# A change to a kernel

A Trainium2 kernel in raw Bass. Each change is traced through the code before it is run; then its result is given, and at the end why.

## The inputs

From the reference program:

~~~python
kernel_name = 'mk_hybrid_d1_jaxref_r8_3eaab5'
~~~

The reference program's inputs, by name, type and shape:

~~~text
L0_attn_a_x: float32 [16, 256, 128]
L0_attn_a_w_qkv: float32 [384, 128]
L0_attn_a_w_out: float32 [128, 128]
L0_attn_b_ln_gamma: float32 [128]
L0_attn_b_ln_beta: float32 [128]
L0_attn_b_W_qkv: float32 [128, 384]
L0_attn_b_b_qkv: float32 [384]
L0_attn_b_W_proj: float32 [128, 128]
L0_attn_b_b_proj: float32 [128]
L0_ffn_cn_w1: float32 [128, 128]
L0_ffn_cn_b1: float32 [128]
L0_ffn_cn_w2: float32 [128, 64]
L0_ffn_cn_b2: float32 [64]
L0_ffn_cn_w3: float32 [64, 32]
L0_ffn_cn_b3: float32 [32]
L0_ffn_cn_w4: float32 [32, 1]
L0_ffn_cn_b4: float32 [1]
L0_ffn_gc_w1: float32 [128, 64]
L0_ffn_gc_b1: float32 [64]
L0_ffn_gc_w2: float32 [64, 32]
L0_ffn_gc_b2: float32 [32]
L0_ffn_gc_w3: float32 [32, 1]
L0_ffn_gc_b3: float32 [1]
L0_ffn_adaptive_range: float32 [1]
~~~

## The kernel

This version passes the check below. Parts that the changes do not touch are left out, as marked.

~~~python
from contextlib import ExitStack
import numpy as np
import concourse.bass as bass
from concourse import mybir
from concourse.alu_op_type import AluOpType as ALU
ACT = mybir.ActivationFunctionType
F32 = mybir.dt.float32
F32R = mybir.dt.float32r
BF16 = mybir.dt.bfloat16
AX = mybir.AxisListType.X
NB, T, D = 16, 256, 128
P = 128
NT = NB * T // P
H, DH = 16, 8
G, HG = 4, 4
GW = HG * DH
SL = 3 * GW
VB = 48
EPS = 1e-5
NEG = -1e30
# ... lines 21 to 26 stand in the diff
    eng.wait_ge(sem, value)
def over_batches(eng, body):
    for b in (0, 1):
        body(b, b % 2, b, 2)
    with eng.Fori(1, NB // 2 - 1) as it:
        body(2 * it, 0, 2, 2)
        body(2 * it + 1, 1, 2, 2)
    for b in (NB - 2, NB - 1):
        body(b, b % 2, 2, NB - 1 - b)
def build(nc, x, w_qkv, w_out, ln_gamma, ln_beta, W_qkv, b_qkv, W_proj, b_proj,
          cn_w1, cn_b1, cn_w2, cn_b2, cn_w3, cn_b3, cn_w4, cn_b4,
          gc_w1, gc_b1, gc_w2, gc_b2, gc_w3, gc_b3, adaptive_range, out):
    with ExitStack() as ctx:
        def sb(name, shape, dt=F32):
# ... lines 41 to 46 stand in the diff
        S["causal_qk"] = sb("causal_qk", [P, 2, P], BF16)
        S["causal_kq"] = sb("causal_kq", [P, 2, P], BF16)
        S["head_rows"] = sb("head_rows", [P, HG])
# ... lines 50 to 56 left out
        S["bproj"] = sb("bproj", [P, D])
        S["gamma"] = sb("gamma", [P, 1])
        S["beta"] = sb("beta", [P, 1])
# ... lines 60 to 66 stand in the diff
        S["cb3"] = sb("cb3", [P, 1])
        S["cb4"] = sb("cb4", [P, 1])
        S["g1"] = sb("g1", [P, D // 2])
        S["g2"] = sb("g2", [D // 2, D // 4])
        S["g3"] = sb("g3", [D // 4, P])
        S["g3c"] = sb("g3c", [D // 4, 1])
        S["gb1"] = sb("gb1", [D // 2, 1])
# ... lines 74 to 83 stand in the diff
        attention(nc, S, "a")
        feed_forward(nc, S, "f", None)
        attention(nc, S, "b")
        feed_forward(nc, S, "s", out)
def setup(nc, S, x, w_qkv, w_out, ln_gamma, ln_beta, W_qkv, b_qkv, W_proj, b_proj,
          cn_w1, cn_b1, cn_w2, cn_b2, cn_w3, cn_b3, cn_w4, cn_b4,
          gc_w1, gc_b1, gc_w2, gc_b2, gc_w3, gc_b3, adaptive_range):
    with ExitStack() as ctx:
        wa = ctx.enter_context(nc.sbuf_tensor("set_wa", [P, 3, D], F32))
        woa = ctx.enter_context(nc.sbuf_tensor("set_woa", [P, D], F32))
        woap = ctx.enter_context(nc.sbuf_tensor("woap", [P, D], F32))
# ... lines 95 to 102 stand in the diff
        x_in, w_in = sem("x_in"), sem("w_in")
        zeroed, shaped, made = sem("zeroed"), sem("shaped"), sem("made")
        permuted, turned = sem("permuted"), sem("turned")
        ctx.enter_context(nc.allow_non_contiguous_dma(reason="a few hundred bias values, once"))
        block = ctx.enter_context(nc.Block())
        X = S["X"]
        tiles = x.rearrange("b (t p) d -> p (b t) d", p=P)
        loads = [
            (wa[:], w_qkv.rearrange("(t p) c -> p t c", p=P)), (woa[:], w_out), (wb[:], W_qkv),
            (S["gamma"][:], ln_gamma.unsqueeze(1)), (S["beta"][:], ln_beta.unsqueeze(1)),
            (S["bproj"][:], b_proj.partition_broadcast(P)),
            (S["w1"][:], cn_w1), (S["w2"][:], cn_w2), (S["g1"][:], gc_w1), (S["g2"][:], gc_w2),
            (S["cb1"][:], cn_b1.unsqueeze(1)), (S["gb1"][:], gc_b1.unsqueeze(1)), (S["gb2"][:], gc_b2.unsqueeze(1)),
            (S["g3c"][:], gc_w3), (S["cb4"][:], cn_b4.partition_broadcast(P)),
            (S["gb3"][:], gc_b3.partition_broadcast(P)), (S["ar"][:], adaptive_range.partition_broadcast(P)),
# ... lines 118 to 136 left out
        def _(sp):
            for n in range(4):
                sp.dma_start(X[:, 8 * n:8 * n + 8, :], tiles[:, 8 * n:8 * n + 8, :]).then_inc(x_in, 16)
            for dst, src in loads[::2]:
                sp.dma_start(dst, src).then_inc(w_in, 16)
            sp.wait_ge(zeroed, 1)
            for dst, src in after_zero:
                sp.dma_start(dst, src).then_inc(w_in, 16)
            sp.wait_ge(x_in, 64)
        @block.scalar
        def _(act):
            for dst, src in loads[1::2]:
                act.dma_start(dst, src).then_inc(w_in, 16)
        @block.gpsimd
        def _(pool):
            g = nc.gpsimd
            g.memset(S["w3"][:], 0.0).then_inc(zeroed, 1)
            g.memset(S["ident"][:], 0.0)
# ... lines 155 to 164 stand in the diff
            g.affine_select(out=mask[:, 0, :], in_=mask[:, 0, :], compare_op=ALU.is_ge, fill=NEG,
                            base=0, pattern=[[-1, P]], channel_multiplier=1)
            g.affine_select(out=mask[:, 1, :], in_=mask[:, 1, :], compare_op=ALU.is_ge, fill=NEG,
# ... lines 168 to 188 stand in the diff
        def _(dve):
            v = nc.vector
            dve.wait_ge(w_in, 16 * NLOAD)
            dve.wait_ge(shaped, 2)
# ... lines 193 to 195 left out
            last.then_inc(permuted, 1)
            v.tensor_reduce(S["head_rows"][:], band[:], AX, ALU.add)
# ... lines 198 to 207 stand in the diff
            for n in range(2):
                v.tensor_copy(S["wqkb"][:, n, :, :].rearrange("p g (s r) -> p g s r", s=3), slots(wb[:, n * D:(n + 1) * D]))
            v.tensor_copy(S["wvb"][:].rearrange("p (w n r) -> p w n r", w=2, n=2),
                          wb[:, 2 * D:3 * D].rearrange("p (n w r) -> p w n r", n=2, w=2))
            dve.wait_ge(turned, 1)
            for n in range(2):
                v.tensor_copy(S["wqka"][:, n, :, :].rearrange("p g (s r) -> p g s r", s=3), slots(ps[:, 0, n * D:(n + 1) * D]))
            v.tensor_copy(S["wva"][:].rearrange("p (w n r) -> p w n r", w=2, n=2),
                          ps[:, 0, 2 * D:3 * D].rearrange("p (n w r) -> p w n r", n=2, w=2))
            v.tensor_copy(S["woa"][:], ps[:, 1, 0:D]).then_inc(made, 1)
            dve.wait_ge(made, 1)
        @block.tensor
        def _(pe):
            pe.wait_ge(w_in, 16 * NLOAD)
            pe.wait_ge(shaped, 2)
            for n in range(3):
                nc.tensor.transpose(ps[:, 0, n * D:(n + 1) * D], wa[:, n, :], S["ident"][:])
            pe.wait_ge(permuted, 1)
            nc.tensor.transpose(ps[:, 1, 0:D], woap[:], S["ident"][:]).then_inc(turned, 1)
def attention(nc, S, ph):
    causal = ph == "a"
    scale = float(np.float32(1) / np.sqrt(DH).astype(np.float32)) if causal else float(DH ** -0.5)
    PW = 384 if causal else 512
    X, ident = S["X"], S["ident"]
    wqk, wv, wo = S["wqk" + ph], S["wv" + ph], S["wo" + ph]
    with ExitStack() as ctx:
        def sb(name, shape, dt=F32):
            return ctx.enter_context(nc.sbuf_tensor(name + "_" + ph, shape, dt))
        def sem(name):
            return ctx.enter_context(nc.semaphore(name + "_" + ph))
        stats = sb("stats", [P, 2, 6])
        mv = sb("mv", [P, 2, 2])
        veps = sb("veps", [P, 2])
        rstd = sb("rstd", [P, 2])
        centred = sb("centred", [P, 2, D])
        xn0 = sb("xn0", [P, 2, D])
        xn = sb("xn", [P, 2, D])
# ... lines 245 to 251 left out
        os_ = sb("os", [P, 2 * T])
        rec = sb("rec", [P, 4 * 2 * HG])
        y = sb("y", [P, 2, D])
        yT = sb("yT", [P, T])
        ps = ctx.enter_context(nc.psum_tensor("ps_" + ph, [P, 8, 512], F32))
        ST = [ps[:, n, :] for n in range(2)]
        MX = [ps[:, 2 + n, :] for n in range(2)]
        O, GEN, TR, TAIL = (ps[:, n, :] for n in range(4, 8))
        xt, vg, gen, mt, mx, st, pv, ot, yt, pj = (sem(n) for n in (
            "xt_b", "vg_b", "gen_u", "mt_u", "mx_h", "st_h", "pv_u", "ot_b", "yt_b", "pj_b"))
        mrow, hi, kmr2, ex, osb, xnt, ytc = (sem(n) for n in ("mrow_u", "hi_u", "km2_u", "ex_h", "osb_b", "xnt_b", "ytc_b"))
        lo, red, mr, yn, res, vxr, lnr = (sem(n) for n in (
            "lo_u", "red_h", "mr_u", "yn_b", "res_b", "vx_b", "ln_b"))
# ... lines 265 to 270 stand in the diff
        @block.gpsimd
        def _(pool):
# ... lines 273 to 279 left out
            def norm(b, k):
                n, final = NORMS * b + k, k == NORMS - 1
                pool.wait_ge(vepsr, n + 1)
                nc.gpsimd.tensor_tensor(rstd[:], veps[:], S["minus_half"][:, 0:2], ALU.pow)
                src = xn0[:] if k else X[:, bass.ds(2 * b, 2), :]
                mean = mv[:, :, 0].unsqueeze(2).broadcast_to([P, 2, D])
                nc.gpsimd.tensor_tensor(centred[:], src, mean, ALU.subtract).then_inc(rsq, 1)
                pool.wait_ge(rsq, n + 1)
                if final:
                    wait(pool, xt, b)
                nc.gpsimd.tensor_tensor((xn if final else xn0)[:], centred[:], rstd[:].unsqueeze(2).broadcast_to([P, 2, D]),
                                        ALU.mult).then_inc(lnr if final else xn0r, 1)
            def mask_k(b, g):
                pool.wait_ge(lo, 4 * b + g + 1)
                nc.gpsimd.tensor_tensor(km[0:SL, g, 0:2, :], qk[0:SL, g, 1, :].bitcast(F32).unsqueeze(1).broadcast_to([SL, 2, T]),
# ... lines 295 to 303 stand in the diff
                    if ahead or g < 1:
# ... lines 305 to 322 stand in the diff
            def diagonal(bank):
                return bank.rearrange("p (n a k) -> p n a k", n=2, a=2)[:, :, 0, :]
            def turn_x(b):
                wait(pe, lnr, b + 1)
                wait(pe, res, b - 2)
                wait(pe, vxr, b)
                for t in range(2):
                    last = t_.transpose(TAIL[:, t * P:(t + 1) * P], xn[:, t, :], ident[:])
                last.then_inc(xt, 1)
            def make_v(b, par):
                wait(pe, xnt, b + 1)
                wait(pe, ytc, b - 1)
                for t in range(2):
                    last = t_.matmul(TAIL[:, t * P:(t + 1) * P], xnT[:, par, t * P:(t + 1) * P], wv[:], start=True, stop=True)
# ... lines 337 to 401 left out
            def turn_o(b, has_x):
                wait(pe, osb, b + 1)
                wait(pe, res, b)
# ... lines 405 to 470 left out
        def _(act):
            a = nc.scalar
            def copy_xT(b, par):
                act.wait_ge(xt, b + 1)
                if causal:
                    a.activation(xnT[:, par, :], TAIL[:, 0:T], ACT.Identity).then_inc(xnt, 1)
                else:
                    a.activation(xnT[:, par, :], TAIL[:, 0:T], ACT.Identity, bias=S["beta"][:],
                                 scale=S["gamma"][:]).then_inc(xnt, 1)
            def high_parts(b, g):
                act.wait_ge(gen, 4 * b + g + 1)
                if causal:
                    a.activation(qk[0:SL, g, :, :].rearrange("p n t -> p (n t)"), GEN[0:SL, :], ACT.Identity).then_inc(hi, 1)
                else:
                    for n in range(2):
                        last = a.activation(qk[0:SL, g, n, :], GEN[0:SL, n * T:(n + 1) * T], ACT.Identity,
                                            bias=S["bqk"][0:SL, n, g:g + 1])
                    last.then_inc(hi, 1)
            def mask_k(b, g):
                act.wait_ge(lo, 4 * b + g + 1)
                for i in (2, 3):
                    last = a.activation(km[0:SL, g, i, :], qk[0:SL, g, 1, :].bitcast(F32), ACT.Copy,
                                        scale=S["head_rows"][0:SL, i:i + 1])
                last.then_inc(kmr2, 1)
            def max_row(b, g):
                act.wait_ge(mt, 4 * b + g + 1)
                a.activation(qk[SL:P, g, 0, :], TR[SL:P, 0:T], ACT.Identity).then_inc(mrow, 1)
            def exponentials(b, g, i):
                act.wait_ge(st, 16 * b + 4 * g + i + 1)
                a.activation(probs[:, g % 2, i, 0:PW], ST[i % 2][:, 0:PW], ACT.Exp, scale=scale).then_inc(ex, 1)
            def copy_o(b):
                act.wait_ge(pv, 4 * b + 4)
                wait(act, ot, b)
                a.activation(os_[:], O, ACT.Identity).then_inc(osb, 1)
            def copy_yT(b):
                act.wait_ge(yt, b + 1)
                wait(act, pj, b)
                a.activation(yT[:], TAIL[:, 0:T], ACT.Identity).then_inc(ytc, 1)
# ... lines 509 to 540 left out
        def _(dve):
            v = nc.vector
            def source(b, k, t):
                return xn0[:, t, :] if k else X[:, bass.ds(2 * b + t, 1), :].rearrange("p a d -> p (a d)")
            def norm_sums(b, k):
                if k:
                    dve.wait_ge(xn0r, b + 1)
                else:
                    wait(dve, lnr, b)
                for t in range(2):
                    last = v.bn_stats(stats[:, t, :], source(b, k, t))
                last.then_inc(ln_step, 1)
            def norm_moments(b, k):
                for t in range(2):
                    last = v.bn_aggr(mv[:, t, :], stats[:, t, :])
                last.then_inc(ln_step, 1)
                dve.wait_ge(ln_step, 2 * (NORMS * b + k) + 2)
                v.tensor_scalar(veps[:], mv[:, :, 1], EPS, None, ALU.add).then_inc(vepsr, 1)
            def layernorm(b):
                for k in range(NORMS):
                    norm_sums(b, k)
                    dve.wait_ge(ln_step, 2 * (NORMS * b + k) + 1)
# ... lines 563 to 585 left out
            def maxima(b, g, heads):
                for i in heads:
# ... lines 588 to 591 left out
                    else:
                        v.reduce_max(rmax[:, g % 2, i, 0:2], MX[i % 2].rearrange("p (n k) -> p n k", k=T), AX).then_inc(red, 1)
            def spread_maxima(b, g):
# ... lines 595 to 601 left out
                v.tensor_scalar(o, r[:, :, 0:2].rearrange("p i t -> p t i"), -1.0, None, ALU.mult).then_inc(mr, 1)
            def normalise(b):
# ... lines 604 to 606 left out
                if causal:
# ... lines 608 to 614 left out
                wait(dve, yt, b)
                v.tensor_tensor(y[:].rearrange("p t (n d) -> p (t n) d", d=DH), o[:, :, 0:DH],
# ... lines 617 to 624 stand in the diff
                    (b2, g2), (b3, g3) = ((b + (g + n) // G, (g + n) % G) for n in (2, 3))
                    if behind == 2 and g == 0:
                        add_residual(b - 2)
                    if more or g < 2:
                        maxima(b2, g2, (0, 1))
                    if more or g < 1:
                        low_parts(b3, g3)
                    if behind and g == 1:
# ... lines 633 to 644 stand in the diff
                        spread_maxima(b2, g2)
            for g in range(G):
                v.tensor_copy(km[SL:P, g, :, :], S["max_row"][SL:P, :].unsqueeze(2).broadcast_to([P - SL, HG, T]))
# ... lines 648 to 655 left out
            maxima(0, 1, range(HG))
            spread_maxima(0, 1)
# ... lines 658 to 667 stand in the diff
    with ExitStack() as ctx:
        def sb(name, shape, dt=F32):
# ... lines 670 to 741 stand in the diff
                if j % 2 == 0:
                    wait(pe, g2a, n // 2 - 1)
                r = 64 * (j % 2)
                m_.matmul(H2[j // 2][r:r + 64, :], S["w2"][:], h1[:, j % 2, :], start=True, stop=True).then_inc(h2m, 1)
            def layer3(k, n):
                pe.wait_ge(g2a, 2 * k + n + 1)
                wait(pe, g3a, k)
                m_.matmul(H3[64 * n:64 * n + 64, :], S["w3"][:], h2[:, n, :], start=True, stop=True).then_inc(h3m, 1)
# ... lines 750 to 763 stand in the diff
                    layer3(k - 1, 1)
                layer1(k, 1)
# ... lines 766 to 819 stand in the diff
                wait(act, h2m, n - 1)
                a.activation(h1[:, j % 2, :], H1[j % 2], ACT.Gelu, bias=S["cb1"][:]).then_inc(g1a, 1)
            def gelu2(k, n):
                act.wait_ge(h2m, HB * k + 2 * n + 2)
                wait(act, h3m, 2 * k + n - 1)
                a.activation(h2[:, n, :], H2[n], ACT.Gelu, bias=S["cb2"][:]).then_inc(g2a, 1)
            def gelu3(k):
                act.wait_ge(h3m, 2 * k + 2)
                wait(act, h4m, k)
# ... lines 829 to 836 stand in the diff
                    gelu2(k - 1, 1)
                    gelu3(k - 1)
# ... lines 839 to 946 stand in the diff
          "L0_ffn_cn_w1", "L0_ffn_cn_b1", "L0_ffn_cn_w2", "L0_ffn_cn_b2", "L0_ffn_cn_w3", "L0_ffn_cn_b3",
          "L0_ffn_cn_w4", "L0_ffn_cn_b4", "L0_ffn_gc_w1", "L0_ffn_gc_b1", "L0_ffn_gc_w2", "L0_ffn_gc_b2",
# ... lines 949 to 964 left out
~~~

## The check

Each version is built for the chip and then run in the instruction-level simulator with its race detector on. The run must end, and the outputs must be finite and agree with the reference within bounds. A version can fail by a data race, a semaphore race, a deadlock, NaN or inf, wrong values, a read of memory that it has not written, or a refusal by the build. The simulator fills memory that was never written with NaN and refuses most reads of bytes that still belong to an earlier tile.

## Change 1, to the kernel above

~~~diff
--- before.py
+++ after.py
@@ -21,6 +21,7 @@
 CH = 512
 NCH = NB * T // CH
 CYCLES = 3
+SIGNS = (1.0, -1.0, 1.0)
 def wait(eng, sem, value):
     if isinstance(value, int) and value <= 0:
         return
@@ -41,6 +42,7 @@
             return ctx.enter_context(nc.sbuf_tensor(name, shape, dt))
         S = {}
         S["X"] = sb("X", [P, NT, D])
+        S["N"] = sb("N", [P, NT, D])
         S["ident"] = sb("ident", [P, P])
         S["minus_half"] = sb("minus_half", [P, 4])
         S["ident_h"] = sb("ident_h", [P, P], BF16)
@@ -60,7 +62,7 @@
         S["w1"] = sb("w1", [P, D])
         S["w2"] = sb("w2", [P, D // 2])
         S["w3"] = sb("w3", [P, D // 2])
-        S["w4"] = sb("w4", [P, P])
+        S["w4"] = sb("w4", [P, 4])
         S["w4c"] = sb("w4c", [P, 1])
         S["cb1"] = sb("cb1", [P, 1])
         S["cb2"] = sb("cb2", [P, 1])
@@ -74,10 +76,8 @@
         S["gb2"] = sb("gb2", [D // 4, 1])
         S["gb3"] = sb("gb3", [P, 1])
         S["ar"] = sb("ar", [P, 1])
-        S["ar3"] = sb("ar3", [P, 1])
+        S["ar3"] = sb("ar3", [P, 3])
         S["ar7"] = sb("ar7", [P, 1])
-        S["twist"] = sb("twist", [P, P])
-        S["pick"] = sb("pick", [P, 4, P], F32R)
         setup(nc, S, x, w_qkv, w_out, ln_gamma, ln_beta, W_qkv, b_qkv, W_proj, b_proj,
               cn_w1, cn_b1, cn_w2, cn_b2, cn_w3, cn_b3, cn_w4, cn_b4,
               gc_w1, gc_b1, gc_w2, gc_b2, gc_w3, gc_b3, adaptive_range)
@@ -95,8 +95,7 @@
         wb = ctx.enter_context(nc.sbuf_tensor("set_wb", [P, 3 * D], F32))
         band = ctx.enter_context(nc.sbuf_tensor("band", [P, HG, 4], F32))
         mask = ctx.enter_context(nc.sbuf_tensor("mask", [P, 2, P], F32))
-        pickf = ctx.enter_context(nc.sbuf_tensor("pickf", [P, 4, P], F32))
-        blocks = ctx.enter_context(nc.sbuf_tensor("blocks", [P, 4, GW], F32))
+        blocks = ctx.enter_context(nc.sbuf_tensor("blocks", [P, 4], F32))
         ps = ctx.enter_context(nc.psum_tensor("ps_setup", [P, 2, 512], F32))
         def sem(name):
             return ctx.enter_context(nc.semaphore("set_" + name))
@@ -155,10 +154,8 @@
             g.memset(mask[:], 0.0)
             g.memset(band[:], 1.0)
             g.memset(S["max_row"][:], 0.0)
-            g.memset(pickf[:], 0.0)
             g.memset(blocks[:], 1.0)
-            g.memset(S["minus_half"][:], -0.5)
-            g.memset(S["twist"][:], 0.0).then_inc(zeroed, 1)
+            g.memset(S["minus_half"][:], -0.5).then_inc(zeroed, 1)
             pool.wait_ge(zeroed, 2)
             g.affine_select(out=S["ident"][:], in_=S["ident"][:], compare_op=ALU.not_equal, fill=1.0,
                             base=0, pattern=[[-1, P]], channel_multiplier=1)
@@ -168,21 +165,15 @@
                             base=0, pattern=[[1, P]], channel_multiplier=-1)
             g.affine_select(out=S["max_row"][:], in_=S["max_row"][:], compare_op=ALU.not_equal, fill=1.0,
                             base=-SL, pattern=[[-DH, HG]], channel_multiplier=1)
-            g.affine_select(out=pickf[:], in_=pickf[:], compare_op=ALU.not_equal, fill=1.0,
-                            base=0, pattern=[[-32, 4], [0, P]], channel_multiplier=1)
-            for c0, shift, sign in ((0, 64, 1.0), (32, 64, -1.0), (64, -64, -1.0), (96, -64, 1.0)):
-                g.affine_select(out=S["twist"][:, c0:c0 + 32], in_=S["twist"][:, c0:c0 + 32],
-                                compare_op=ALU.not_equal, fill=sign, base=-(c0 + shift),
-                                pattern=[[-1, 32]], channel_multiplier=1)
             g.affine_select(out=band[:], in_=band[:], compare_op=ALU.is_ge, fill=0.0,
                             base=0, pattern=[[-DH, HG], [-GW, 4]], channel_multiplier=1)
             g.affine_select(out=blocks[:], in_=blocks[:], compare_op=ALU.is_ge, fill=0.0,
-                            base=0, pattern=[[-GW, 4], [0, GW]], channel_multiplier=1).then_inc(shaped, 1)
+                            base=0, pattern=[[-GW, 4]], channel_multiplier=1).then_inc(shaped, 1)
             pool.wait_ge(shaped, 1)
             g.affine_select(out=band[:], in_=band[:], compare_op=ALU.is_ge, fill=0.0,
                             base=DH - 1, pattern=[[DH, HG], [GW, 4]], channel_multiplier=-1)
             g.affine_select(out=blocks[:], in_=blocks[:], compare_op=ALU.is_ge, fill=0.0,
-                            base=GW - 1, pattern=[[GW, 4], [0, GW]], channel_multiplier=-1).then_inc(shaped, 1)
+                            base=GW - 1, pattern=[[GW, 4]], channel_multiplier=-1).then_inc(shaped, 1)
         def slots(v):
             return v.rearrange("p (g r) -> p g r", r=GW).unsqueeze(2).broadcast_to([v.shape[0], G, 3, GW])
         @block.vector
@@ -198,10 +189,10 @@
             v.tensor_copy(S["ident_h"][:], S["ident"][:])
             v.tensor_copy(S["causal_qk"][:], mask[:, 0, :].unsqueeze(1).broadcast_to([P, 2, P]))
             v.tensor_copy(S["causal_kq"][:], mask[:, 1, :].unsqueeze(1).broadcast_to([P, 2, P]))
-            v.tensor_copy(S["pick"][:], pickf[:])
-            v.tensor_scalar(S["w4"][:], blocks[:].rearrange("p j c -> p (j c)"), S["w4c"][:], None, ALU.mult)
+            v.tensor_scalar(S["w4"][:], blocks[:], S["w4c"][:], None, ALU.mult)
             v.tensor_copy(S["g3"][:], S["g3c"][:].broadcast_to([D // 4, P]))
-            v.tensor_scalar(S["ar3"][:], S["ar"][:], 0.3, None, ALU.mult)
+            for n, sign in enumerate(SIGNS):
+                v.tensor_scalar(S["ar3"][:, n:n + 1], S["ar"][:], 0.3 * sign, None, ALU.mult)
             v.tensor_scalar(S["ar7"][:], S["ar"][:], 0.7, None, ALU.mult)
             v.tensor_scalar(S["cb4"][:], S["cb4"][:], 0.5, None, ALU.mult)
             v.tensor_scalar(S["gb3"][:], S["gb3"][:], 0.5, None, ALU.mult)
@@ -265,6 +256,13 @@
         ln_step, max_step, rec_step = sem("ln_step"), sem("max_step"), sem("rec_step")
         vepsr, xn0r = sem("veps_n"), sem("xn0_b")
         filled, rsq, kmr = sem("filled"), sem("rsqrt_n"), sem("km_u")
+        ostats = sb("ostats", [P, 2, 6])
+        omv = sb("omv", [P, 2, 2, 2])
+        oveps = sb("oveps", [P, 2, 2])
+        orstd = sb("orstd", [P, 2, 2])
+        ocentred = sb("ocentred", [P, 2, 2, D])
+        out_step, ovepsr = sem("out_step"), sem("oveps_b")
+        orsq, onr, biased = sem("orsqrt_b"), sem("out_norm_b"), sem("biased_b")
         NORMS = 1 if causal else 2
         REC_STEPS = 1 if causal else 2
         block = ctx.enter_context(nc.Block())
@@ -295,9 +293,17 @@
                                         S["head_rows"][0:SL, 0:2].unsqueeze(2).broadcast_to([SL, 2, T]),
                                         ALU.mult).then_inc(kmr, 1)
             def add_bias(b):
-                pool.wait_ge(res, b + 1)
+                pool.wait_ge(rsq, NORMS * b + 1)
                 t = X[:, bass.ds(2 * b, 2), :]
-                nc.gpsimd.tensor_tensor(t, t, S["bproj"][:].unsqueeze(1).broadcast_to([P, 2, D]), ALU.add)
+                nc.gpsimd.tensor_tensor(t, t, S["bproj"][:].unsqueeze(1).broadcast_to([P, 2, D]), ALU.add).then_inc(biased, 1)
+            def out_norm(b, par):
+                pool.wait_ge(ovepsr, b + 1)
+                nc.gpsimd.tensor_tensor(orstd[:, par, :], oveps[:, par, :], S["minus_half"][:, 0:2], ALU.pow)
+                mean = omv[:, par, :, 0].unsqueeze(2).broadcast_to([P, 2, D])
+                nc.gpsimd.tensor_tensor(ocentred[:, par], X[:, bass.ds(2 * b, 2), :], mean, ALU.subtract).then_inc(orsq, 1)
+                pool.wait_ge(orsq, b + 1)
+                nc.gpsimd.tensor_tensor(S["N"][:, bass.ds(2 * b, 2), :], ocentred[:, par],
+                                        orstd[:, par, :].unsqueeze(2).broadcast_to([P, 2, D]), ALU.mult).then_inc(onr, 1)
             def batch(b, par, behind, ahead):
                 for g in range(G):
                     b3, g3 = b + (g + 3) // G, (g + 3) % G
@@ -305,18 +311,22 @@
                         mask_k(b3, g3)
                     if ahead == 2 and g >= G - 1 - NORMS and g < G - 1:
                         norm(b + 2, g - (G - 1 - NORMS))
-                    if behind == 2 and g == 0 and not causal:
-                        add_bias(b - 2)
+                    if ahead == 2 and g == 2 and not causal:
+                        add_bias(b + 2)
+                    if behind == 2 and g == (1 if causal else 3):
+                        out_norm(b - 2, par)
             for k in range(NORMS):
                 norm(0, k)
             for g in range(3):
                 mask_k(0, g)
             for k in range(NORMS):
                 norm(1, k)
+            if not causal:
+                add_bias(0)
+                add_bias(1)
             over_batches(pool, batch)
-            if not causal:
-                add_bias(NB - 2)
-                add_bias(NB - 1)
+            out_norm(NB - 2, 0)
+            out_norm(NB - 1, 1)
         @block.tensor
         def _(pe):
             t_ = nc.tensor
@@ -617,8 +627,21 @@
                                 rec[:].unsqueeze(2).broadcast_to([P, 4 * 2 * HG, DH]), ALU.mult).then_inc(yn, 1)
             def add_residual(b):
                 dve.wait_ge(pj, b + 1)
+                if not causal:
+                    dve.wait_ge(biased, b + 1)
                 t = X[:, bass.ds(2 * b, 2), :]
                 v.tensor_tensor(t, TAIL[:, 0:T].rearrange("p (t d) -> p t d", t=2), t, ALU.add).then_inc(res, 1)
+            def out_sums(b):
+                dve.wait_ge(res, b + 1)
+                for t in range(2):
+                    last = v.bn_stats(ostats[:, t, :], X[:, bass.ds(2 * b + t, 1), :].rearrange("p a d -> p (a d)"))
+                last.then_inc(out_step, 1)
+            def out_moments(b, par):
+                for t in range(2):
+                    last = v.bn_aggr(omv[:, par, t, :], ostats[:, t, :])
+                last.then_inc(out_step, 1)
+                dve.wait_ge(out_step, 2 * b + 2)
+                v.tensor_scalar(oveps[:, par, :], omv[:, par, :, 1], EPS, None, ALU.add).then_inc(ovepsr, 1)
             def batch(b, par, behind, ahead):
                 more = ahead > 0
                 for g in range(G):
@@ -633,12 +656,18 @@
                         normalise(b - 1)
                     if more and g == 3:
                         copy_v(b + 1, 1 - par)
+                    if behind == 2 and g == 0:
+                        out_sums(b - 2)
+                        dve.wait_ge(out_step, 2 * b - 3)
+                        wait(dve, onr, b - 2)
                     norm = {3 - NORMS: 0, 2: NORMS - 1}.get(g) if ahead == 2 else None
                     if norm is not None:
                         norm_sums(b + 2, norm)
                         dve.wait_ge(ln_step, 2 * (NORMS * (b + 2) + norm) + 1)
                     if more or g < 2:
                         maxima(b2, g2, (2, 3))
+                    if behind == 2 and g == 0:
+                        out_moments(b - 2, par)
                     if norm is not None:
                         norm_moments(b + 2, norm)
                     if more or g < 2:
@@ -658,10 +687,16 @@
             layernorm(1)
             over_batches(dve, batch)
             add_residual(NB - 2)
+            out_sums(NB - 2)
             normalise(NB - 1)
+            dve.wait_ge(out_step, 2 * NB - 3)
+            out_moments(NB - 2, 0)
             add_residual(NB - 1)
+            out_sums(NB - 1)
+            dve.wait_ge(out_step, 2 * NB - 1)
+            out_moments(NB - 1, 1)
 def feed_forward(nc, S, ph, out):
-    X, ident = S["X"], S["ident"]
+    X, N, ident = S["X"], S["N"], S["ident"]
     TT = CH // P
     HB = NCH // 2
     STEPS = 2 * CYCLES
@@ -670,72 +705,63 @@
             return ctx.enter_context(nc.sbuf_tensor(name + "_" + ph, shape, dt))
         def sem(name):
             return ctx.enter_context(nc.semaphore(name + "_" + ph))
-        o = sb("o", [P, NCH, CH])
-        t = sb("t", [P, NCH, CH])
-        xn = sb("xn", [P, 2, TT, D])
-        stats = sb("stats", [P, TT, 6])
-        mv = sb("mv", [P, 2, TT, 2])
-        veps = sb("veps", [P, 2, TT])
-        rstd = sb("rstd", [P, 2, TT])
+        O1 = sb("O1", [P, NT, D])
+        before, after = (N, O1, N), (O1, N, X)
+        oT = sb("oT", [P, 2, HB, CH])
+        prod = sb("prod", [P, 2, TT, D])
         sums = sb("sums", [P, NB])
-        gh1 = sb("gh1", [D // 2, NB])
-        gh2 = sb("gh2", [D // 4, NB])
-        gate = sb("gate", [P, NB])
-        offs = sb("offs", [P, NB])
-        off = sb("off", [P, 2, 2])
+        gh1 = sb("gh1", [D // 2, NB // 2])
+        gh2 = sb("gh2", [D // 4, NB // 2])
+        gate = sb("gate", [P, 2, NB // 2])
+        offs = sb("offs", [P, 2, NB // 2])
+        off = sb("off", [P, 2, TT * HB, 3])
         h1 = sb("h1", [P, 2, CH])
         h2 = sb("h2", [P, 2, CH])
         h3 = sb("h3", [P, CH])
-        th = sb("th", [P, CH])
-        c = sb("c", [P, CH])
-        chigh = sb("chigh", [P, CH], F32R)
-        clow = sb("clow", [P, CH], F32R)
-        z_o = sb("z_o", [P, 2, CH])
-        z_t = sb("z_t", [P, 2, CH])
+        th = sb("th", [P, TT * HB])
+        cm = sb("cm", [P, TT * HB, 3])
+        c = sb("c", [P, 2, TT * HB, 3])
         ps = ctx.enter_context(nc.psum_tensor("ps_" + ph, [P, 8, CH], F32))
-        H1, H2, BC = [ps[:, n, :] for n in (0, 1)], [ps[:, n, :] for n in (2, 3)], [ps[:, n, :] for n in (4, 5)]
+        H1, H2, TU = [ps[:, n, :] for n in (0, 1)], [ps[:, n, :] for n in (2, 3)], [ps[:, n, :] for n in (4, 5)]
         H3, H4 = ps[:, 6, :], ps[:, 7, :]
-        lnr, ln_step, xt, ocp, tw, tcp = (sem(n) for n in ("ln_c", "ln_step", "xt_c", "o_c", "tw_c", "t_c"))
-        gmm, gact, goff, off_step = (sem(n) for n in ("gate_mm", "gate_act", "offsets", "off_step"))
-        h1m, h2m, h3m, h4m, bcm = (sem(n) for n in ("h1m", "h2m", "h3m", "h4m", "bcm"))
-        g1a, g2a, g3a, tha = (sem(n) for n in ("g1a", "g2a", "g3a", "tha"))
-        c_step, cr, zr, odone = (sem(n) for n in ("c_step", "c_ready", "z_ready", "o_done"))
-        tdone, fin, xdone = sem("t_done"), sem("fin"), sem("x_done")
-        vepsr, rsq = sem("veps_c"), sem("rsqrt_c")
-        stored = sem("stored")
+        turned, gmm, h1m, h2m, h3m, h4m = (sem(n) for n in ("turned", "gate_mm", "h1m", "h2m", "h3m", "h4m"))
+        copied, gact, g1a, g2a, g3a, tha = (sem(n) for n in ("copied", "gate_act", "g1a", "g2a", "g3a", "tha"))
+        goff, off_step, c_step, cr = (sem(n) for n in ("offsets", "off_step", "c_step", "c_ready"))
+        prod_step, updated = sem("prod_step"), sem("updated")
+        based, stored = sem("based"), sem("stored")
         block = ctx.enter_context(nc.Block())
-        def over_chunks(eng, body):
-            for i in range(2):
-                body(i, i % 2)
-            with eng.Fori(1, NCH // 2) as it:
-                body(2 * it, 0)
-                body(2 * it + 1, 1)
+        def tiles_of(buffer, k, j):
+            n = TT * (HB * (k % 2) + j)
+            return buffer[:, n:n + TT, :]
         @block.tensor
         def _(pe):
             m_ = nc.tensor
-            def turn(i, par):
-                wait(pe, lnr, i + 1)
-                wait(pe, ocp, i - 1)
-                for n in range(TT):
-                    last = m_.transpose(H1[par][:, n * P:(n + 1) * P], xn[:, par, n, :], ident[:])
-                last.then_inc(xt, 1)
-                wait(pe, ocp, i + 1)
-                wait(pe, tcp, i - 1)
-                m_.matmul(H2[par], S["twist"][:], o[:, bass.ds(i, 1), :].rearrange("p a n -> p (a n)"),
-                          start=True, stop=True).then_inc(tw, 1)
-            over_chunks(pe, turn)
-            m_.matmul(H3[0:D // 2, 0:NB], S["g1"][:], sums[:], start=True, stop=True).then_inc(gmm, 1)
-            pe.wait_ge(gact, 1)
-            m_.matmul(H3[0:D // 4, 0:NB], S["g2"][:], gh1[:], start=True, stop=True).then_inc(gmm, 1)
-            pe.wait_ge(gact, 2)
-            m_.matmul(H3[:, 0:NB], S["g3"][:], gh2[:], start=True, stop=True).then_inc(gmm, 1)
-            pe.wait_ge(gact, 3)
-            pe.wait_ge(tcp, NCH)
+            def turn(k, j):
+                n = HB * k + j
+                wait(pe, updated, HB * (k - 2) + j + 1 if k >= 2 else 0)
+                wait(pe, copied, n - 1)
+                src = tiles_of(before[k // 2], k, j)
+                for q in range(TT):
+                    last = m_.transpose(TU[n % 2][:, q * P:(q + 1) * P], src[:, q, :], ident[:])
+                last.then_inc(turned, 1)
+            def gate_layer(blk, layer):
+                cols = NB // 2
+                if layer == 0:
+                    pe.wait_ge(copied, HB * (blk + 1))
+                    wait(pe, tha, blk)
+                    m_.matmul(H4[0:D // 2, 0:cols], S["g1"][:], sums[:, cols * blk:cols * (blk + 1)], start=True,
+                              stop=True).then_inc(gmm, 1)
+                elif layer == 1:
+                    pe.wait_ge(gact, 3 * blk + 1)
+                    m_.matmul(H4[0:D // 4, 0:cols], S["g2"][:], gh1[:], start=True, stop=True).then_inc(gmm, 1)
+                else:
+                    pe.wait_ge(gact, 3 * blk + 2)
+                    m_.matmul(H4[:, 0:cols], S["g3"][:], gh2[:], start=True, stop=True).then_inc(gmm, 1)
             def layer1(k, j):
                 n = HB * k + j
-                wait(pe, odone, HB * (k - 2) + j + 1 if k >= 2 else 0)
+                pe.wait_ge(copied, n + 1)
                 wait(pe, g1a, n - 1)
-                m_.matmul(H1[j % 2], S["w1"][:], o[:, HB * (k % 2) + j, :], start=True, stop=True).then_inc(h1m, 1)
+                m_.matmul(H1[j % 2], S["w1"][:], oT[:, k % 2, j, :], start=True, stop=True).then_inc(h1m, 1)
             def layer2(k, j):
                 n = HB * k + j
                 pe.wait_ge(g1a, n + 1)
@@ -750,14 +776,13 @@
             def layer4(k):
                 pe.wait_ge(g3a, k + 1)
                 wait(pe, tha, k)
-                m_.matmul(H4, S["w4"][:], h3[:], start=True, stop=True).then_inc(h4m, 1)
-            def spread(k, j):
-                n = HB * k + j
-                if j == 0:
-                    pe.wait_ge(cr, k + 1)
-                wait(pe, zr, n - 1)
-                m_.matmul(BC[j % 2], S["pick"][:, j, :], chigh[:], start=True, stop=False)
-                m_.matmul(BC[j % 2], S["pick"][:, j, :], clow[:], start=False, stop=True).then_inc(bcm, 1)
+                if k < 2:
+                    pe.wait_ge(gact, 3 * (k + 1))
+                for q in range(TT):
+                    last = m_.matmul(H4[:, HB * q:HB * (q + 1)], h3[:, q * P:(q + 1) * P], S["w4"][:], start=True, stop=True)
+                last.then_inc(h4m, 1)
+            for j in range(HB):
+                turn(0, j)
             for k in range(STEPS):
                 layer1(k, 0)
                 if k:
@@ -766,54 +791,50 @@
                 if k:
                     layer4(k - 1)
                 layer2(k, 0)
+                if k < 2:
+                    gate_layer(k, 0)
                 layer1(k, 2)
-                if k:
-                    spread(k - 1, 0)
                 layer2(k, 1)
+                if k < 2:
+                    gate_layer(k, 1)
                 layer1(k, 3)
-                if k:
-                    spread(k - 1, 1)
+                if k < STEPS - 1:
+                    turn(k + 1, 0)
                 layer2(k, 2)
-                if k:
-                    spread(k - 1, 2)
+                if k < 2:
+                    gate_layer(k, 2)
+                if k < STEPS - 1:
+                    turn(k + 1, 1)
                 layer3(k, 0)
                 layer2(k, 3)
-                if k:
-                    spread(k - 1, 3)
-            k = STEPS - 1
-            layer3(k, 1)
-            layer4(k)
-            pe.wait_ge(g1a, HB * STEPS)
-            def turn_back(n):
-                pe.wait_ge(odone, HB * (STEPS - 2) + n + 1)
-                wait(pe, xdone, n - 1)
-                for q in range(TT):
-                    last = m_.transpose(H1[n % 2][:, q * P:(q + 1) * P], o[:, n, q * P:(q + 1) * P], ident[:])
-                last.then_inc(fin, 1)
-            for j in range(HB):
-                turn_back(j)
-                spread(k, j)
-            for j in range(HB):
-                turn_back(HB + j)
+                if k < STEPS - 1:
+                    turn(k + 1, 2)
+                    turn(k + 1, 3)
+            layer3(STEPS - 1, 1)
+            layer4(STEPS - 1)
         @block.scalar
         def _(act):
             a = nc.scalar
-            def copies(i, par):
-                act.wait_ge(xt, i + 1)
-                for n in range(2):
-                    last = a.activation(o[:, bass.ds(i, 1), n * T:(n + 1) * T].rearrange("p a n -> p (a n)"),
-                                        H1[par][:, n * T:(n + 1) * T], ACT.Identity,
-                                        accum_out=sums[:, bass.ds(2 * i + n, 1)])
-                last.then_inc(ocp, 1)
-                act.wait_ge(tw, i + 1)
-                a.activation(t[:, bass.ds(i, 1), :].rearrange("p a n -> p (a n)"), H2[par], ACT.Identity).then_inc(tcp, 1)
-            over_chunks(act, copies)
-            act.wait_ge(gmm, 1)
-            a.activation(gh1[:], H3[0:D // 2, 0:NB], ACT.Gelu, bias=S["gb1"][:], scale=1.0 / T).then_inc(gact, 1)
-            act.wait_ge(gmm, 2)
-            a.activation(gh2[:], H3[0:D // 4, 0:NB], ACT.Gelu, bias=S["gb2"][:]).then_inc(gact, 1)
-            act.wait_ge(gmm, 3)
-            a.activation(gate[:], H3[:, 0:NB], ACT.Tanh, bias=S["gb3"][:], scale=0.5).then_inc(gact, 1)
+            def copy(k, j):
+                n = HB * k + j
+                act.wait_ge(turned, n + 1)
+                wait(act, h1m, HB * (k - 2) + j + 1 if k >= 2 else 0)
+                if k < 2:
+                    for m in range(2):
+                        last = a.activation(oT[:, k % 2, j, m * T:(m + 1) * T], TU[n % 2][:, m * T:(m + 1) * T],
+                                            ACT.Identity, accum_out=sums[:, 2 * n + m:2 * n + m + 1])
+                else:
+                    last = a.activation(oT[:, k % 2, j, :], TU[n % 2], ACT.Identity)
+                last.then_inc(copied, 1)
+            def gate_activation(blk, layer):
+                cols = NB // 2
+                act.wait_ge(gmm, 3 * blk + layer + 1)
+                if layer == 0:
+                    a.activation(gh1[:], H4[0:D // 2, 0:cols], ACT.Gelu, bias=S["gb1"][:], scale=1.0 / T).then_inc(gact, 1)
+                elif layer == 1:
+                    a.activation(gh2[:], H4[0:D // 4, 0:cols], ACT.Gelu, bias=S["gb2"][:]).then_inc(gact, 1)
+                else:
+                    a.activation(gate[:, blk, :], H4[:, 0:cols], ACT.Tanh, bias=S["gb3"][:], scale=0.5).then_inc(gact, 1)
             def gelu1(k, j):
                 n = HB * k + j
                 act.wait_ge(h1m, n + 1)
@@ -829,8 +850,10 @@
                 a.activation(h3[:], H3, ACT.Gelu, bias=S["cb3"][:]).then_inc(g3a, 1)
             def tanh(k):
                 act.wait_ge(h4m, k + 1)
-                wait(act, cr, k)
-                a.activation(th[:], H4, ACT.Tanh, bias=S["cb4"][:], scale=0.5).then_inc(tha, 1)
+                wait(act, c_step, k)
+                a.activation(th[:], H4[:, 0:TT * HB], ACT.Tanh, bias=S["cb4"][:], scale=0.5).then_inc(tha, 1)
+            for j in range(HB):
+                copy(0, j)
             for k in range(STEPS):
                 gelu1(k, 0)
                 if k:
@@ -839,108 +862,91 @@
                 gelu1(k, 1)
                 if k:
                     tanh(k - 1)
+                if k < 2:
+                    gate_activation(k, 0)
                 gelu1(k, 2)
+                if k < 2:
+                    gate_activation(k, 1)
                 gelu1(k, 3)
+                if k < 2:
+                    gate_activation(k, 2)
+                if k < STEPS - 1:
+                    copy(k + 1, 0)
                 gelu2(k, 0)
-            k = STEPS - 1
-            gelu2(k, 1)
-            gelu3(k)
-            tanh(k)
+                if k < STEPS - 1:
+                    for j in range(1, HB):
+                        copy(k + 1, j)
+            gelu2(STEPS - 1, 1)
+            gelu3(STEPS - 1)
+            tanh(STEPS - 1)
         @block.vector
         def _(dve):
             v = nc.vector
-            def source(i, n):
-                return X[:, bass.ds(TT * i + n, 1), :].rearrange("p a d -> p (a d)")
-            def norm_sums(i):
-                for n in range(TT):
-                    last = v.bn_stats(stats[:, n, :], source(i, n))
-                last.then_inc(ln_step, 1)
-            def norm_moments(i, par):
-                for n in range(TT):
-                    last = v.bn_aggr(mv[:, par, n, :], stats[:, n, :])
-                last.then_inc(ln_step, 1)
-                dve.wait_ge(ln_step, 2 * i + 2)
-                v.tensor_scalar(veps[:, par, :], mv[:, par, :, 1], EPS, None, ALU.add).then_inc(vepsr, 1)
-            def norm_apply(i, par):
-                dve.wait_ge(rsq, i + 1)
-                wait(dve, xt, i - 1)
-                for n in range(TT):
-                    last = v.tensor_scalar(xn[:, par, n, :], source(i, n), mv[:, par, n, 0:1], rstd[:, par, n:n + 1],
-                                           ALU.subtract, ALU.mult)
-                last.then_inc(lnr, 1)
-            def norm(i, par):
-                norm_sums(i)
-                dve.wait_ge(ln_step, 2 * i + 1)
-                if not (isinstance(i, int) and i == 0):
-                    norm_apply(i - 1, 1 - par)
-                norm_moments(i, par)
-            over_chunks(dve, norm)
-            norm_apply(NCH - 1, 1)
-            dve.wait_ge(gact, 3)
-            v.tensor_scalar(offs[:], gate[:], S["ar7"][:], 0.1, ALU.mult, ALU.add).then_inc(off_step, 1)
-            dve.wait_ge(off_step, 1)
-            for j in range(HB):
-                r = slice(32 * j, 32 * j + 32)
-                last = v.tensor_copy(off[r, :, :], offs[r, :].rearrange("p (a j h) -> p a j h", a=2, j=HB)[:, :, j, :])
-            last.then_inc(goff, 1)
-            dve.wait_ge(goff, 1)
+            def offsets(blk):
+                dve.wait_ge(gact, 3 * (blk + 1))
+                v.tensor_scalar(offs[:, blk, :], gate[:, blk, :], S["ar7"][:], 0.1, ALU.mult, ALU.add).then_inc(off_step, 1)
+                dve.wait_ge(off_step, blk + 1)
+                batch_of = offs[:, blk, :].rearrange("p (j h) -> p h j", h=2).unsqueeze(2).broadcast_to([P, 2, TT // 2, HB])
+                for n, sign in enumerate(SIGNS):
+                    last = v.tensor_scalar(off[:, blk, :, n].rearrange("p (h l j) -> p h l j", h=2, j=HB), batch_of,
+                                           sign, None, ALU.mult)
+                last.then_inc(goff, 1)
             def coupling(k):
                 dve.wait_ge(tha, k + 1)
-                for n in range(2):
-                    last = v.tensor_scalar(c[:, n * T:(n + 1) * T], th[:, n * T:(n + 1) * T], S["ar3"][:],
-                                           off[:, k % 2, n:n + 1], ALU.mult, ALU.add)
-                last.then_inc(c_step, 1)
-                dve.wait_ge(c_step, 2 * k + 1)
-                wait(dve, bcm, HB * k)
-                v.tensor_copy(chigh[:], c[:]).then_inc(c_step, 1)
-                dve.wait_ge(c_step, 2 * k + 2)
-                v.tensor_tensor(clow[:], c[:], chigh[:].bitcast(F32), ALU.subtract).then_inc(cr, 1)
+                v.tensor_tensor(cm[:], th[:].unsqueeze(2).broadcast_to([P, TT * HB, 3]),
+                                S["ar3"][:].unsqueeze(1).broadcast_to([P, TT * HB, 3]), ALU.mult).then_inc(c_step, 1)
+                dve.wait_ge(c_step, k + 1)
+                if k < 2:
+                    dve.wait_ge(goff, k + 1)
+                v.tensor_tensor(c[:, k % 2], cm[:], off[:, k % 2], ALU.add).then_inc(cr, 1)
             def update(k, j):
-                n, q = HB * k + j, HB * (k % 2) + j
-                again = k < STEPS - 2
-                dve.wait_ge(bcm, n + 1)
-                wait(dve, tdone, HB * (k - 2) + j + 1 if k >= 2 else 0)
-                z = v.tensor_tensor(z_t[:, j % 2, :], BC[j % 2], t[:, q, :], ALU.mult)
-                if again:
-                    wait(dve, tdone, n - 1)
-                    z = v.tensor_tensor(z_o[:, j % 2, :], BC[j % 2], o[:, q, :], ALU.mult)
-                z.then_inc(zr, 1)
-                dve.wait_ge(zr, n + 1)
-                v.tensor_tensor(o[:, q, :], o[:, q, :], z_t[:, j % 2, :], ALU.add).then_inc(odone, 1)
-            dve.wait_ge(tcp, NCH)
-            for k in range(1, STEPS):
-                coupling(k - 1)
-                for j in range(HB):
-                    update(k - 1, j)
-            def add(n):
-                dve.wait_ge(fin, n + 1)
-                x = X[:, TT * n:TT * (n + 1), :].rearrange("p a d -> p (a d)")
-                v.tensor_tensor(x, H1[n % 2], x, ALU.add).then_inc(xdone, 1)
-            k = STEPS - 1
-            coupling(k)
-            for j in range(HB):
-                add(j)
-                update(k, j)
-            for j in range(HB):
-                add(HB + j)
+                n = HB * k + j
+                src = tiles_of(before[k // 2], k, j)
+                cj = c[:, k % 2].rearrange("p (q j) s -> p q j s", j=HB)[:, :, j, :]
+                if j == 0:
+                    dve.wait_ge(cr, k + 1)
+                for half in range(2):
+                    this, other = slice(64 * half, 64 * half + 64), slice(64 - 64 * half, 128 - 64 * half)
+                    last = v.tensor_tensor(prod[:, j % 2, :, this].rearrange("p q (s r) -> p q s r", s=2),
+                                           src[:, :, other].rearrange("p q (s r) -> p q s r", s=2),
+                                           cj[:, :, half:half + 2].unsqueeze(3).broadcast_to([P, TT, 2, D // 4]), ALU.mult)
+                last.then_inc(prod_step, 1)
+            def finish(k, j):
+                n = HB * k + j
+                dst = tiles_of(after[k // 2], k, j)
+                dve.wait_ge(prod_step, n + 1)
+                if k // 2 == CYCLES - 1:
+                    dve.wait_ge(based, n - HB * (STEPS - 2) + 1)
+                    base = dst
+                else:
+                    base = tiles_of(before[k // 2], k, j)
+                v.tensor_tensor(dst, base, prod[:, j % 2], ALU.add).then_inc(updated, 1)
+            for k in range(STEPS):
+                if k < 2:
+                    offsets(k)
+                coupling(k)
+                update(k, 0)
+                for j in range(1, HB):
+                    if k * HB + j >= 2:
+                        dve.wait_ge(updated, HB * k + j - 1)
+                    update(k, j)
+                    finish(k, j - 1)
+                finish(k, HB - 1)
         @block.gpsimd
         def _(pool):
-            def inverse_root(i, par):
-                pool.wait_ge(vepsr, i + 1)
-                nc.gpsimd.tensor_tensor(rstd[:, par, :], veps[:, par, :], S["minus_half"][:, 0:TT], ALU.pow).then_inc(rsq, 1)
-            over_chunks(pool, inverse_root)
-            for k in range(STEPS - 2):
+            for k in (STEPS - 2, STEPS - 1):
                 for j in range(HB):
-                    q = HB * (k % 2) + j
-                    pool.wait_ge(zr, HB * k + j + 1)
-                    nc.gpsimd.tensor_tensor(t[:, q, :], t[:, q, :], z_o[:, j % 2, :], ALU.subtract).then_inc(tdone, 1)
+                    pool.wait_ge(updated, HB * (k - 2) + j + 1)
+                    x = tiles_of(X, k, j)
+                    nc.gpsimd.tensor_tensor(x, x, tiles_of(before[CYCLES - 1], k, j), ALU.add).then_inc(based, 1)
         if out is not None:
             tiles = out.rearrange("b (t p) d -> p (b t) d", p=P)
             @block.sync
             def _(sp):
-                for n in range(NCH):
-                    sp.wait_ge(xdone, n + 1)
-                    sp.dma_start(tiles[:, TT * n:TT * (n + 1), :], X[:, TT * n:TT * (n + 1), :]).then_inc(stored, 16)
+                for k in (STEPS - 2, STEPS - 1):
+                    for j in range(HB):
+                        sp.wait_ge(updated, HB * k + j + 1)
+                        sp.dma_start(tiles_of(tiles, k, j), tiles_of(X, k, j)).then_inc(stored, 16)
                 sp.wait_ge(stored, 16 * NCH)
 INPUTS = ["L0_attn_a_x", "L0_attn_a_w_qkv", "L0_attn_a_w_out", "L0_attn_b_ln_gamma", "L0_attn_b_ln_beta",
           "L0_attn_b_W_qkv", "L0_attn_b_b_qkv", "L0_attn_b_W_proj", "L0_attn_b_b_proj",
~~~

### Trace

1. Hunks in order. `SIGNS` is added. `S["N"]` is added, `S["w4"]` shrinks to [P,4], `ar3` grows to [P,3], and `twist` and `pick` go. In setup, `pickf` goes, `blocks` becomes [P,4], and the `zeroed` increment moves to the `minus_half` memset. Attention gains `ostats, omv, oveps, orstd, ocentred` and semaphores `out_step, ovepsr, orsq, onr, biased`; `add_bias` moves ahead of the residual; pool gets `out_norm`, DVE gets `out_sums/out_moments`. Feed-forward is rewritten: state stays in token layout (`N`, `O1`, `X`), PE turns it into `TU` (banks 4,5), ACT copies to `oT`, the gate goes through H4 (bank 7), layer 4 is token-major, and DVE updates.

2. Setup. `zeroed` is 1 from `w3` and 2 from the last memset; `pool.wait_ge(zeroed, 2)` still holds. `w4` = `blocks` × `w4c`: block j is 1 for GW·j ≤ p < GW·j+32. `blocks` is complete at `shaped` 2, which DVE waits on. `ar3[:, n]` reads `S["ar"]` under `w_in`. In-place `cb4` is old code. This closes.

3. Space. Removed from `S` per partition: w4 512→16, twist 512, pick 2048; added N, 32·128·4 = 16384. Feed-forward removes o and t (16384 each), xn 4096, th, c, chigh, clow 2048 each, z_o and z_t 4096 each, about 53 KiB. It adds O1 16384, oT 2·4·512·4 = 16384, prod 4096, about 37 KiB. Attention adds ocentred 2048 plus small tiles on top of N. Feed-forward nets about flat. Attention with X and N at 32 KiB has qk at 8 KiB and km at 16 KiB visible in use; the total cannot be formed, but growth there is about 16 KiB.

4. Does attention b's `add_bias(b)` race the norm's reads of X? It waits `rsq` ≥ 2b+1: `rsq` follows the `centred` subtract of k=0, the pool's read of X. DVE's `bn_stats` of X for k=0 preceded `vepsr`, which preceded that subtract. With k=1, source is `xn0`. Both reads are closed. For batches 0 and 1 the calls come after norm(1,·), and for b+2 at g==2 after norm k=0 at g=1. `rsq` reaches 2(b+2)+1 at g=1. The order of `biased` increments is 0,1,2,…, all pool.

5. Does anything else read X for b before residual? In phase a there is no bias. `add_residual` waits `pj` and `biased` ≥ b+1. It runs at b+2, while `biased` for b is done at b-2's iteration. No deadlock.

6. `out_norm(b-2, par)` at g=1 (causal) or 3: waits `ovepsr` ≥ b-1, from `out_moments(b-2)` on DVE at g=0. DVE's `out_moments` at batch b g=0 needs `wait(dve, onr, b - 2)`: onr for batches 0..b-3 done. At b=2 the value is 0. At b=3 it needs onr ≥ 1: out_norm(0), issued in pool batch 2 at g=1 or 3. In pool batch 2, before g=3 (phase b): mask_k(b3,g3) waits `lo`, which DVE issues in earlier steps: pool g=3 of batch 2 masks (3,2), whose low_parts DVE issues at batch 2 g=3. DVE at batch 3 g=0 has issued that already. Norm(4,0), norm(4,1) at pool g=1,2 need vepsr from DVE at batch 2 g=1,2. add_bias(4) is after. Order is satisfied. Does DVE between wait on pool's later work? DVE batch 2 g=2 norm_sums(4,1) waits `xn0r`, from norm(4,0) at pool g=1. Fine.

7. Parity: par = b%2, and b-2 has the same parity. `omv[:, par]` for b-2 is rewritten at b; its previous reader out_norm(b-4) is covered by onr ≥ b-2. `oveps` likewise. `ostats` is written by out_sums(b-2) while bn_aggr of b-3 read it; both on DVE, with `out_step` ≥ 2(b-3)+2 waited before `oveps`. `dve.wait_ge(out_step, 2 * b - 3)`: out_sums(b-2) brings it to 2(b-2)+1 = 2b-3. Right; the Fori version uses b as an expression. In the tail: out_sums(14) → 29 = 2·16-3; out_sums(15) → 31. The tail moments (14) write omv[0] with last reader out_norm(12): waited? Batch 15's g=0 body requires behind==2, so `wait(dve, onr, 13)` covers out_norm(12). For out_moments(15,1): previous reader out_norm(13), executed by pool in batch 15. The required onr is 14. DVE in batch 15 waited only onr ≥ 13. After that, is there an indirect order? The overwrite is `bn_aggr` into omv[:,1] and then `oveps[:,1]`.

8. Is out_norm(13)'s reading ordered before out_moments(15,1) otherwise? Readers: pool `pow` reads oveps[1], subtract reads omv[1], issued in pool batch 15 at g=1 (causal). After that pool has, in batch 15, mask_k only if ahead or g<1; ahead = 0 at b=15, so mask_k only at g=0, before out_norm. Then out_norm(14,0) waits ovepsr ≥ 15, out_norm(15,1). DVE's tail: add_residual(14) waits `pj`, a PE signal; normalise(15); out_moments(14,0); add_residual(15). No DVE wait touches onr, orsq or a pool semaphore after out_norm(13). In phase a `biased` is not waited on. In phase b, `biased` ≥ 16 is reached in batch 13, earlier still. PE waits on pool's km semaphore, last from pool g=0 of batch 15, before out_norm(13). So could a chain exist? `kmr`, `rsq`, `xn0r` all precede. None found in printed lines.

9. The same question for out_moments(14,0): the reader is out_norm(12) → onr 13, waited in batch 15. Ordered. So only omv[:,1] and oveps[:,1] of batch 15 are exposed. The earlier requirement per body is `wait(onr, b-2)`, i.e. for out_moments(b-2) it covers batches up to b-3, where b-4 would suffice; for 15 the needed value is 14, and the tail has none. Timing would order them easily, since DVE does much of batch 15's work after ovepsr 14, but no semaphore does. A race detector keyed on ordering would flag an unordered WAR: DVE writes `omv[:, 1]`, pool read it.

10. Could omitted lines order them? Lines of DVE `normalise` and `spread_maxima` lie outside the print; pool's lines 273-279 hold setup fills (`filled`). A DVE wait on `onr` cannot be in unchanged lines, because the name is new, and pool issues no old-named increment after batch 15's g=0 apart from none. So the gap stands.

11. Feed-forward, briefly. `turn(k,j)`: k=2 waits updated ≥ j+1, so O1 exists. `copy` waits `turned`; TU slot reuse waits `copied` n-1. Gate: H4 read by tanh; gate_layer(1,0) waits tha ≥ 1, and PE issues layer4(0) before it at k=1. layer4(0) waits gact 3. ACT's gate_activation(0,2) comes before. gate_layer(0,2) follows turn(1,1), which waits copied ≥ 4: done. turn(1,1) as n=5 waits copied ≥ 4, fine. turn(1,2), n=6, waits copied 5, copy(1,0), issued before gelu2(0,0). PE layer2(0,3) precedes. No cycle.

12. DVE `coupling` writes `cm`: the previous add read it, ordered by engine and `cr`/`updated` waits. tanh waits c_step ≥ k before rewriting th. Pool rewrites X after `updated`, X += N, read as `base` under `based`; O1 and N halves per block agree. `prod` slot reuse waits updated HB·k+j-1. For `update(k,0)`, finish(k-1,2) was issued but finish(k-1,3) was just issued; slot 0's reader is (k-1,2), and in the coupling DVE waits tha and c_step; the increments of the same in-order engine stand behind these, so a wait on c_step k+1 follows finish completion.

13. Forecast: the surest ordering gap is DVE's tail `out_moments(NB - 1, 1)` overwriting `omv[:, 1]` and `oveps[:, 1]` with nothing waiting on `onr` ≥ 14 for pool's out_norm(13). It would be met in attention a, before the feed-forward. Remaining values look correct, so a data race is the expected first failure.

Verdict before the run: it fails with a data race (chance of passing: 22 in 100).

### Result

The version failed with a data race.

~~~text
RaceCondition: Single-core race (core 0)
WRITE(omv_a) without proper synchronization with prior op READ(omv_a) which is Pool instruction #178, but this WRITE is only synchronized with Pool instructions through #176.
Prior Instruction I-378 :  PL TensorTensor out=[dt.float32@ocentred_a_set+256:[[512, 128], [1, 256]]] in=[dt.float32@X_set+3328:[[4096, 128], [1, 256]], dt.float32@omv_a_set+4:[[8, 128], [2, 2], [0, 128]]] op=AluOpType.subtract  update:S[orsqrt_b_a]++1
Current Instruction I-3232 : DVE BNStatsAggregate wait:S[out_step_a]>=31 out=[dt.float32@omv_a_set+4:[[8, 128], [1, 2]]] in=[dt.float32@ostats_a_set:[[12, 128], [1, 6]]] 
~~~

## Trying a fix

Steps 7 to 9 found this fault. The prior Pool read at `X_set+3328`, tile 26, is `out_norm(13)`'s subtract of `omv_a`; the DVE `BNStatsAggregate` waiting `out_step_a` ≥ 31 is `out_moments(NB - 1, 1)`. The tail lacks `onr` ≥ 14, which also has to cover `oveps[:, 1]`.

~~~diff
--- before.py
+++ after.py
@@ -691,4 +691,5 @@
             normalise(NB - 1)
             dve.wait_ge(out_step, 2 * NB - 3)
+            dve.wait_ge(onr, NB - 2)
             out_moments(NB - 2, 0)
             add_residual(NB - 1)
~~~

`onr` reaches 14 when `out_norm(13)` ends, so its reads precede the rewrites of `omv[:, 1]` and `oveps[:, 1]`. It needs only `ovepsr` 14, given in DVE's batch 15 at `g == 0`, so no deadlock appears. Placed before `out_moments(NB - 2, 0)`, the wait also precedes increment 15, which needs `ovepsr` 15. No space is added. The main risk is a fault in the rewritten feed-forward, which the first message may have hidden. Chance of passing: 84 in 100.

The patched version passed the check.

The run confirms that the hazard is cured and that no second fault or deadlock shows in the simulator; the patched version was not run on a chip. It adds some order: `out_moments(NB - 2, 0)` needs only `onr` 13, so its overlap with `out_norm(13)` is given up. The wait could stand before `out_moments(NB - 1, 1)`. "It needs only `ovepsr` 14" is false: Pool also waits for `lo` 64 in `mask_k(15, 3)` and for `orsq` 14.

## Why change 1 failed

A slot may be rewritten once a count has shown that its last reader on another engine has finished; a count that the writer's own engine makes, such as `out_step`, does not by itself show that this reader has finished. The Trainium skill's architecture overview gives the ground: engines run independently and synchronise only through semaphores. Before the change these slots did not exist: the moments in `mv` of `feed_forward` were read by DVE itself, and `norm_apply` waited for `rsq` before the `veps` slot came round again. A chip could overwrite batch 13's mean early and spoil `N`, though much DVE work lies between, so it would be rare (not run).

The trace in hindsight. The forecast was right, and steps 7 to 9 decided it. Step 3 is false: "about 53 KiB" is 53248 bytes, 52 KiB, and "about 37 KiB" is 36864 bytes, 36 KiB. Step 11 is false where it says "gate_layer(0,2) follows turn(1,1)"; the code issues `turn(1,0)`, `layer2(0,2)`, `gate_layer(0,2)`, then `turn(1,1)`. Its finding of no cycle could not be tested by the failing run, which stopped in attention a; the patched version passed and bears it out. Steps 8 and 10 lean partly on left-out lines for the absence of another chain; the failing run's message confirms it. Step 3's space doubt is settled, since the kernel was built and ran.

To carry over. When a pipelined stage with two parity slots is peeled into a tail, recompute for each tail call which last reader used its slot and which count covers it, since a wait made in the loop body still holds in the tail, but only up to the count it named: here `onr` 13 covered `out_moments(NB - 2, 0)` and not `out_moments(NB - 1, 1)`.
